# A change to a kernel

A Trainium2 kernel in raw Bass. Each change is traced through the code before it is run; then its result is given, and at the end why.

## The inputs

From the reference program:

~~~python
kernel_name = 'mk_xattn_ffn_d2_seqx_r8_a384c8'
~~~

The reference program's inputs, by name, type and shape:

~~~text
x: float32 [4, 256, 128]
ctx_1024: float32 [4, 64, 128]
L0_xattn_Wq: float32 [128, 128]
L0_xattn_bq: float32 [128]
L0_xattn_Wk: float32 [128, 128]
L0_xattn_bk: float32 [128]
L0_xattn_Wv: float32 [128, 128]
L0_xattn_bv: float32 [128]
L0_xattn_Wo: float32 [128, 128]
L0_xattn_bo: float32 [128]
L0_ffn_gate_w: float32 [8, 128]
L0_ffn_lb_bias: float32 [8]
L0_ffn_w1: float32 [8, 128, 128]
L0_ffn_w2: float32 [8, 128, 128]
L0_ffn_cfc: float32 [128, 128]
L0_ffn_cproj: float32 [128, 128]
L1_xattn_Wk1: float32 [16, 128, 8]
L1_xattn_Wv1: float32 [16, 128, 8]
L1_xattn_Wq1: float32 [16, 128, 8]
L1_xattn_Wo1: float32 [128, 128]
L1_xattn_bo1: float32 [128]
L1_xattn_Wk2: float32 [16, 128, 8]
L1_xattn_Wv2: float32 [16, 128, 8]
L1_xattn_Wq2: float32 [16, 128, 8]
L1_xattn_Wo2: float32 [128, 128]
L1_xattn_bo2: float32 [128]
L1_xattn_Wf: float32 [128, 128]
L1_xattn_bf: float32 [128]
L1_xattn_g1: float32 [128]
L1_xattn_b1: float32 [128]
L1_xattn_g2: float32 [128]
L1_xattn_b2: float32 [128]
L1_xattn_g3: float32 [128]
L1_xattn_b3: float32 [128]
L1_ffn_w_router: float32 [128, 8]
L1_ffn_w_up: float32 [7, 128, 512]
L1_ffn_w_gate: float32 [7, 128, 512]
L1_ffn_w_down: float32 [7, 512, 128]
L1_ffn_ws_up: float32 [128, 512]
L1_ffn_ws_gate: float32 [128, 512]
L1_ffn_ws_down: float32 [512, 128]
~~~

## The kernel

This version passes the check below. Parts that the changes do not touch are left out, as marked.

~~~python
from contextlib import ExitStack
import numpy as np
import concourse.bass as bass
import concourse.mybir as mybir
ALU = mybir.AluOpType
ACT = mybir.ActivationFunctionType
F32 = mybir.dt.float32
F16 = mybir.dt.float16
BF16 = mybir.dt.bfloat16
U32 = mybir.dt.uint32
I32 = mybir.dt.int32
AX_X = mybir.AxisListType.X
P = 128
B, S, SC = 4, 256, 64
H, D = 16, 8
G, T = 2, 4
GT = T * P
QUADS, SLOT = 4, 32
# ... lines 19 to 21 left out
DV = D + 1
# ... lines 23 to 27 left out
ROUTED, SPILL = 7, 3
TILES = ROUTED + SPILL
SLOTS = TILES * P
TILE_ORDER = [0, 1, 2, 7, 3, 4, 5, 8, 6, 9]
NOWHERE = 4096.0
PIECE = 3 * HID
# ... lines 34 to 41 left out
USED = [4 * P, E0 * P, 9 * P] + [PIECE] * E1
LAST = {0: 3, 1: 15, 2: 3}
GROUP_LEAD = 1.1
# ... lines 45 to 51 stand in the diff
    after = {}
    def chain(seq, *first):
        prev = list(first)
        for e in seq:
            after.setdefault(e, []).extend(prev)
            prev = [e]
        return prev[0]
    def also(e, *before):
        after[e].extend(before)
    ctx = chain([("split", 0), ("ctx",), ("bias",)])
    k0 = chain([("kblocks", 0, 0)], chain([("stack", "k0", 0, j) for j in range(2)], chain([("nat", "k0", 0)], ctx)))
    masks0 = chain([("masks0",)], ctx)
    masks1 = chain([("masks1",)], masks0)
# ... lines 65 to 72 left out
    def stack(name, g, *first):
        return chain([("stack", name, g, j) for j in range(QUADS)], chain([("nat", name, g)], *first))
    def attention(a, g, k, q):
        before, line = [k, q], []
# ... lines 77 to 85 left out
        for i, s in enumerate(line):
            chain([("scores", *s), plow(*s), ("pv", *s)])
            also(("scores", *s), ("negmax", a, s[1]), masks0)
            if i:
                for kind in ("scores", "pv"):
                    also((kind, *s), (kind, *line[i - 1]))
            if i >= 2:
                also(plow(*s), plow(*line[i - 2]))
# ... lines 94 to 100 stand in the diff
    def normed(name, g, *first):
        return chain([("turn", name, g)], ln(name, g, *first))
    def ln(name, g, *first):
# ... lines 104 to 115 left out
    def experts1(g, normed, turned):
        chain([("xsplit", g)], normed)
        gate = chain([("gate1", g), ("rank", g)], turned)
        spots = chain([("onehot", g)], gate, *[("back", 0, CH + TILES - 1)] * g)
# ... lines 120 to 125 stand in the diff
        line = [(g, k) for k in range(CH + TILES)]
        for i, s in enumerate(line):
            shared = i < CH
# ... lines 129 to 139 left out
                also(("up1", *s), *[(kind, g, tile // 4) for kind in ("sort_high", "sort_low")])
                also(("up1", *s), ("split_low", FIRST1 + 1 + tile if tile < ROUTED else PIECES - 1, 2))
                if i > CH:
                    also(("downr", *s), ("downr", *line[i - 1]))
                chain([("back", *s)], ("downr", *s), ("onehot_t", g, tile))
# ... lines 145 to 147 left out
    for g in range(G):
# ... lines 149 to 155 left out
        e = normed("x2", g, e)
        also(("ln_plain", "x2", g), ("vctx", 2))
        also(("turn", "x2", g), ("split_low", 2, 2))
# ... lines 159 to 165 stand in the diff
        e = attention(2, g, k2, e)
        e = normed("c", g, e)
        chain([("b3_add", g)], ("ln_plain", "x2", g))
# ... lines 169 to 175 left out
def plow(a, b, u):
# ... lines 177 to 180 left out
def spill_step(n):
    return (n // SPILL, CH + TILE_ORDER.index(ROUTED + n % SPILL))
def parts(e):
# ... lines 184 to 203 left out
        return [("dve", .6 if e[1] == 1 else .82)]
    if k == "up0":
        return [("pe", .87), ("act", 1.2), ("dve", .69)] if e[2] else [("pe", .65), ("act", .6), ("dve", .7)]
# ... lines 207 to 227 stand in the diff
    return 1 if e[0] in ("max", "scores", "up1", "gate0", "gate1", "rank") else len(parts(e)) - 1
# ... lines 229 to 235 stand in the diff
    stages = {e: parts(e) for e in after}
    behind, waiting = {e: [] for e in after}, {}
    for e, before in after.items():
# ... lines 239 to 245 left out
    for (kind, _), line in lines.items():
# ... lines 247 to 260 left out
    def longest(e):
        if e not in todo:
            whole, widest = sum(d + HOP for _, d in stages[e]), max(d for _, d in stages[e])
# ... lines 264 to 272 left out
    holder, bank, table = {}, {}, None
# ... lines 274 to 284 left out
    while open_:
        starts = []
        for e, s in open_:
# ... lines 288 to 290 left out
            needed = list(frees.get((e, s), ()))
# ... lines 292 to 294 left out
            if e[0] == "split" and e[1] >= 2:
                needed += [(("split_low", e[1] - 2, 2), 0)] if e[1] > 2 else [(("split", 0), 0)]
# ... lines 297 to 303 stand in the diff
            if engine == "pe":
                if len(banks(e)) < banks_of(e):
# ... lines 306 to 313 left out
        engine, held = stages[e][s]
# ... lines 315 to 347 left out
def build(nc, x, ctx, const, weights, down0, qkbias, rows, gates, places, spread, out):
    orders, _, bank = schedule()
    engines = ("pe", "act", "dve", "pool")
    nth = {}
    for kind in sorted({e[0] for n in engines for e in orders[n]}):
# ... lines 353 to 357 left out
    for g in range(G):
        scores = [e for e in orders["pe"] if e[0] == "scores" and group(e) == g]
        for i, e in enumerate(scores):
            buffer[e], buffer3[e[1:]] = i % 2, i % NPV
            if i >= 2:
                low = plow(*scores[i - 2][1:])
# ... lines 364 to 369 stand in the diff
    with ExitStack() as stk:
        def sb(name, shape, dt=F32):
            return stk.enter_context(nc.sbuf_tensor(name, shape, dt))
        def sem(name):
            return stk.enter_context(nc.semaphore(name))
# ... lines 375 to 379 left out
        earlier = sb("earlier", [P, P], BF16)
# ... lines 381 to 387 left out
        first_spill = sb("first_spill", [P, 8])
# ... lines 389 to 391 left out
        cmp8 = sb("cmp8", [P, 3, 8])
        ended = sb("ended", [P, 3])
        which = sb("which", [P, G, 4], I32)
# ... lines 395 to 404 left out
        X = sb("X", [P, G, T, P])
# ... lines 406 to 413 left out
        o_n = lnx
        tF = sb("tF", [P, G, GT])
        tH = sb("tH", [P, G, 2, GT], F16)
        tL = sb("tL", [P, G, 2, GT], F16)
# ... lines 418 to 423 left out
        VBX = [sb("VBXh", [P, 2, B, H // 2, 2 * DV], F16), sb("VBXl", [P, 2, B, H // 2, 2 * DV], F16)]
        VS = [sb("VSh", [P, G, T, H, DV], F16), sb("VSl", [P, G, T, H, DV], F16)]
        MX = sb("MX", [P, B, 2, H])
        MP = sb("MP", [P, B, 2, P], BF16)
        MT = sb("MT", [P, B, S], BF16)
        pr = sb("pr", [P, G, 2, GT])
# ... lines 430 to 436 stand in the diff
        i8 = sb("i8", [P, T, 8], U32)
        i8f = sb("i8f", [P, T, 8])
        sel = sb("sel", [P, 2, T, 8])
        r1 = sb("r1", [P, T, 1])
# ... lines 441 to 460 left out
        onehot = route[:].rearrange("p (t s) -> p t s", t=T)
        onehot_t = route[:].rearrange("p (s k) -> p s k", s=TILES)
        hid0 = [[pr[:, g, 0, :], pr[:, g, 1, :], prh[:, g, 0:2, :].rearrange("p a k -> p (a k)").bitcast(F32)] for g in range(G)]
        ps = [stk.enter_context(nc.psum_tensor(f"ps{i}", [P, GT], F32)) for i in range(8)]
        in_ctx, in_cst, in_x, in_small = sem("in_ctx"), sem("in_cst"), sem("in_x"), sem("in_small")
        in_w, in_wd0, out_done = [sem("in_w0"), sem("in_w1")], sem("in_wd0"), sem("out_done")
        zeroed, wpad_zero, xb_ready = sem("zeroed"), sem("wpad_zero"), sem("xb_ready")
        const_ready, bias_rows, bias_ready = sem("const_ready"), sem("bias_rows"), sem("bias_ready")
        ctx_turned, ctx_high, ctx_ready = sem("ctx_turned"), sem("ctx_high"), sem("ctx_ready")
        vctx_mm, vctx_ready = sem("vctx_mm"), sem("vctx_ready")
        w_high, w_ready = sem("w_high"), sem("w_ready")
        in_picks, nat_mm, nat_high, nat_ready = sem("in_picks"), sem("nat_mm"), sem("nat_high"), sem("nat_ready")
        stack_mm, stack_ready = sem("stack_mm"), sem("stack_ready")
# ... lines 474 to 480 stand in the diff
        sc_mm, pr_ready, prh_ready, pv_done = sem("sc_mm"), sem("pr_ready"), sem("prh_ready"), sem("pv_done")
# ... lines 482 to 489 stand in the diff
        spread_split, spread_mm, spread_ready = sem("spread_split"), sem("spread_mm"), sem("spread_ready")
        add_read = sem("add_read")
        in_slots, in_spill = sem("in_slots"), [sem("in_spill0"), sem("in_spill1")]
        routing_ready = sem("routing_ready")
        x_high, x_ready = sem("x_high"), sem("x_ready")
        sel_ready, rank_mm, which_ready, pos_ready = sem("sel_ready"), sem("rank_mm"), sem("which_ready"), sem("pos_ready")
        onehot_ready, sorted_high_mm, sorted_low_mm = sem("onehot_ready"), sem("sorted_high_mm"), sem("sorted_low_mm")
        sorted_high, sorted_low = sem("sorted_high"), sem("sorted_low")
        spots_mm, spots_ready, onehot_t_ready = sem("spots_mm"), sem("spots_ready"), sem("onehot_t_ready")
        downr_mm, y_high, y_ready, back_mm = sem("downr_mm"), sem("y_high"), sem("y_ready"), sem("back_mm")
        dve_step, act_step, pool_step = sem("dve_step"), sem("act_step"), sem("pool_step")
# ... lines 501 to 504 left out
        def consts(name, n):
            return cst[:, CONST[name]:CONST[name] + n]
# ... lines 507 to 514 left out
        LN = {"x0": (X, lnx, 1e-5, None), "x1": (X, lnx, 1e-5, None), "x2": (X, lni, 1e-5, None),
              "a": (act, lnx, 1e-6, ("g1", "b1")), "c": (act, lnx, 1e-6, ("g2", "b2")),
              "f": (act, act, 1e-6, ("g3", "b3")), "x3": (X, lnx, 1e-5, None)}
        TURN = {"x0": (lnx, 0), "o0": (o_n, 1), "x1": (lnx, 0), "x2": (lni, 0), "o1": (o_n, 1),
# ... lines 519 to 528 left out
        SCALE = [float(D) ** -0.5, float(S) ** -0.5, float(SC) ** -0.5]
# ... lines 530 to 532 left out
            return engine.tensor_tensor(prl[:, g, three, 0:width], pr[:, g, buffer[("scores",) + e[1:]], 0:width],
                                        prh[:, g, three, 0:width], ALU.subtract)
# ... lines 535 to 547 left out
        def _(sp):
# ... lines 549 to 560 left out
            sp.dma_start(rowb[:], rows.partition_broadcast(P)).then_inc(in_small, 16)
            sp.dma_start(wg[:], gates).then_inc(in_small, 16)
            piece(1)
            sp.dma_start(wd0[:], down0).then_inc(in_wd0, 16)
            for i in range(2, PIECES):
                piece(i)
            sp.wait_ge(vctx_mm, nth[("vctx", 2)])
            sp.wait_ge(nat_mm, nth[("nat", "k2", 0)])
            sp.dma_start(slots, places.partition_broadcast(P)).then_inc(in_slots, 16)
            sp.wait_ge(w_ready, nth_split[PIECES - 1])
            first = sum(USED[:FIRST1 + 1])
# ... lines 572 to 578 stand in the diff
                r = sp.value_load(which[0:1, g, n % SPILL:n % SPILL + 1], min_val=0, max_val=(ROUTED - 1) * PIECE)
                for a, w in enumerate((wh, wl)):
                    sp.dma_start(spill_w[n % 2][:, a, :], w[:, bass.ds(r + first, PIECE)]).then_inc(in_spill[n % 2], 16)
            for g in range(G):
                sp.wait_ge(add_read, nth[("add1", g, 1)])
                sp.dma_start(out.rearrange("(g t p) d -> p g t d", g=G, p=P)[:, g], X[:, g]).then_inc(out_done, 16)
            sp.wait_ge(out_done, 16 * G)
        @block.gpsimd
        def _(pool):
            step = [0]
            def link(ins):
                step[0] += 1
                ins.then_inc(pool_step, 1)
                pool.wait_ge(pool_step, step[0])
# ... lines 593 to 606 left out
            for e in orders["pool"]:
# ... lines 608 to 625 left out
                elif kind == "split_low":
# ... lines 627 to 630 left out
                    nc.gpsimd.tensor_tensor(wl[:, cols], wraw[:, i % 2, first:end], wh[:, cols],
                                            ALU.subtract).then_inc(w_ready, 1)
                elif kind == "lo1":
                    pool.wait_ge(hi1_ready, nth[("hi1",) + e[1:]])
                    make_hidden_low(nc.gpsimd, e).then_inc(lo1_ready, 1)
                elif kind == "xsplit":
                    g = e[1]
                    pool.wait_ge(x_high, n)
                    nc.gpsimd.tensor_tensor(xhl[g][:, 1], lnx[:, g], xhl[g][:, 0], ALU.subtract).then_inc(x_ready, 1)
                elif kind == "plow_pool":
                    pool.wait_ge(prh_ready, nth[("scores",) + e[1:]])
# ... lines 642 to 652 stand in the diff
                    pe.wait_ge(w_ready, nth_split[i])
                    split_seen[0] = i + 1
            def split_mm(o, a, b, start=True, stop=True, **kw):
# ... lines 656 to 659 left out
            for e in orders["pe"]:
                kind, n = e[0], nth[e]
                o = ps[bank[e][0]] if e in bank else None
                if kind == "ctx":
                    pe.wait_ge(in_ctx, 16)
                    take(bank[e][0], ctx_ready, 1)
                    for t in range(2):
                        mm = nc.tensor.transpose(o[:, t * P:(t + 1) * P], cx[:, t, :], ident)
# ... lines 668 to 673 stand in the diff
                        mm = split_mm(o[:, b * P:(b + 1) * P], both, weight(*WEIGHTS[f"v{e[1]}"]))
                    mm.then_inc(vctx_mm, 1)
                elif kind == "nat":
                    _, name, g = e
# ... lines 678 to 684 stand in the diff
                    take(bank[e][0], nat_ready, n)
                    biased = name in ("q0", "k0")
                    mm = split_mm(o[:, 0:width], weight(*WEIGHTS[name]), src, stop=not biased)
# ... lines 688 to 690 left out
                        mm = nc.tensor.matmul(o[:, 0:width], bsl[:, 0 if name == "q0" else 1, :], ones[:, 0:width],
                                              start=False, stop=True)
# ... lines 693 to 706 left out
                elif kind == "turn":
                    _, name, g = e
                    src = TURN[name][0]
                    if name[:1] == "o":
                        pe.wait_ge(o_ready, nth[("out_norm", int(name[1]), 2 * g + 1)])
# ... lines 712 to 730 stand in the diff
                    take(bank[e][0], max_read, n)
                    q0 = (b % 2) * S
                    if a != 1:
                        if u == 0:
                            pe.wait_ge(stack_ready, nth[("stack", f"q{a}", g, QUADS - 1)])
                            pe.wait_ge(kb_ready, nth[("kblocks", a, 0)])
# ... lines 737 to 765 left out
                elif kind == "scores":
# ... lines 767 to 772 left out
                    q0 = (b % 2) * S
# ... lines 774 to 794 left out
                elif kind == "pv":
                    _, a, b, u = e
                    g = b // 2
                    low = plow(a, b, u)
                    pe.wait_ge(prl_ready[low[0]], nth[low])
# ... lines 800 to 806 stand in the diff
                    if a != 1:
                        for i in range(2):
# ... lines 809 to 814 left out
                    else:
# ... lines 816 to 818 left out
                        v1 = [v[:, g, t0 + 1, u, :] for v in VS]
# ... lines 820 to 822 left out
                        mm = split_mm(o[:, c:c + DV], (ph[:, S:S + P], pl[:, S:S + P]), v1, start=False)
                    mm.then_inc(pv_done, 1)
                elif kind in ("gate0", "gate1"):
# ... lines 826 to 833 stand in the diff
                    mm.then_inc((g0_mm, g1_mm)[l], 1)
                elif kind == "spread":
# ... lines 836 to 866 left out
                elif kind == "up1":
                    _, g, k = e
                    up, gate, _ = expert_weights(g, k)
# ... lines 870 to 873 left out
                    else:
                        tile, spill = TILE_ORDER[k - CH], spill_of(g, k)
# ... lines 876 to 879 left out
                        pe.wait_ge(sorted_high, nth[("sort_high", g, tile // 4)])
                        pe.wait_ge(sorted_low, nth[("sort_low", g, tile // 4)])
# ... lines 882 to 960 left out
        def _(sc):
            step = [0]
            for e in orders["act"]:
                kind, n = e[0], nth[e]
                src = ps[bank[e][0]] if e in bank else None
                if kind == "ctx":
                    sc.wait_ge(ctx_turned, 1)
                    nc.scalar.copy(cxs[0][:], src[:, 0:B * SC]).then_inc(ctx_high, 1)
                elif kind == "nat":
                    _, name, g = e
                    high = natural(name, g)[0]
                    sc.wait_ge(nat_mm, n)
                    if name == "q1":
                        sc.wait_ge(stack_mm, nth[("stack", "k1", g, QUADS - 1)])
                    nc.scalar.copy(high, src[:, 0:high.shape[1]]).then_inc(nat_high, 1)
                elif kind == "stack":
                    sc.wait_ge(stack_mm, n)
                    nc.scalar.copy(stacked(*e[1:]), src[:]).then_inc(stack_ready, 1)
# ... lines 979 to 986 stand in the diff
                elif kind == "scores":
                    _, a, b, u = e
                    g = b // 2
                    sc.wait_ge(sc_mm, n)
                    if e in low_before:
                        kind_before, nth_before = low_before[e]
                        sc.wait_ge(prl_ready[kind_before], nth_before)
                    width = GT if a != 1 else S + P
                    nc.scalar.activation(pr[:, g, buffer[e], 0:width], src[:, 0:width], ACT.Exp,
                                         scale=SCALE[a]).then_inc(pr_ready, 1)
                    if e in nth_pv_before:
                        sc.wait_ge(pv_done, nth_pv_before[e])
# ... lines 999 to 1006 stand in the diff
                elif kind == "spread":
                    sc.wait_ge(spread_mm, n)
                    nc.scalar.copy(wspread[e[1]], src[0:64, :]).then_inc(spread_ready, 1)
                elif kind == "up0":
                    _, g, k, _ = e
                    sc.wait_ge(up_mm[0], n)
                    if k >= 2:
                        sc.wait_ge(hid_ready[0], nth[(kind, g, k - 2, 0)])
# ... lines 1015 to 1034 left out
                elif kind == "ln_plain":
                    _, name, g = e
                    from_, dst, _, _ = LN[name]
                    k = nth[("ln_stats", name, g)] - 1
                    sc.wait_ge(shift_ready, n)
                    for t in range(T):
                        ins = nc.scalar.activation(dst[:, g, t, :], from_[:, g, t, :], ACT.Identity, bias=shift[:, k, t:t + 1],
                                                   scale=rstd[:, k, t:t + 1])
# ... lines 1043 to 1062 left out
        def _(dve):
            step = [0]
            def link(ins):
                step[0] += 1
                ins.then_inc(dve_step, 1)
                dve.wait_ge(dve_step, step[0])
# ... lines 1069 to 1075 left out
            for e in orders["dve"]:
                kind, n = e[0], nth[e]
                src = ps[bank[e][0]] if e in bank else None
# ... lines 1079 to 1105 left out
                elif kind == "vctx":
# ... lines 1107 to 1115 left out
                    for half in range(2):
                        pp = slice(64 * half, 64 * half + 64)
                        from_ = v[pp, :].rearrange("p (be two d) -> p be two d", two=2, d=D)[:, :, half, :]
                        dst = [t[pp, e[1] // 2].rearrange("p b e (two d) -> p (b e) two d", two=2)[:, :, half, 0:D] for t in VBX]
# ... lines 1120 to 1122 left out
                elif kind == "nat":
                    high, low = natural(*e[1:])
                    dve.wait_ge(nat_high, n)
                    nc.vector.tensor_tensor(low, src[:, 0:low.shape[1]], high, ALU.subtract).then_inc(nat_ready, 1)
# ... lines 1127 to 1138 stand in the diff
                        dve.wait_ge(zeroed, 12)
                        dve.wait_ge(stack_ready, nth[("stack", "k1", b // 2, QUADS - 1)])
                        if b >= 2:
                            dve.wait_ge(sc_mm, nth[("scores", 1, b - 2, 15)])
                    else:
                        dve.wait_ge(zeroed, 2)
                        dve.wait_ge(stack_ready, nth[("stack", f"k{a}", 0, 1)])
                        if a == 2:
                            for b_ in range(B):
                                dve.wait_ge(sc_mm, nth[("scores", 0, b_, 3)])
# ... lines 1149 to 1177 left out
                elif kind == "ln_center":
                    _, name, g = e
                    from_, dst, _, affine = LN[name]
# ... lines 1181 to 1186 left out
                elif kind == "ln_norm":
                    _, name, g = e
                    from_, dst, _, affine = LN[name]
# ... lines 1190 to 1212 left out
                elif kind == "negmax":
# ... lines 1214 to 1217 left out
                    nc.vector.scalar_tensor_tensor(MP[:, b, :, H:2 * H], MX[:, b], -1.0, MP[:, b, :, 0:H], ALU.mult,
                                                   ALU.subtract).then_inc(neg_ready, 1)
                elif kind == "plow":
                    dve.wait_ge(prh_ready, nth[("scores",) + e[1:]])
                    make_low(nc.vector, e).then_inc(prl_ready[kind], 1)
                elif kind == "out_norm":
                    _, a, b = e
                    g = b // 2
                    dve.wait_ge(pv_done, nth[("pv", a, b, last_unit[a])])
                    v = ps[SHARED + g][:, 0:2 * H * DV].rearrange("p (q h d) -> p q h d", q=2, d=DV)
# ... lines 1228 to 1238 stand in the diff
                    y = src[:].rearrange("p (t d) -> p t d", t=T)
# ... lines 1240 to 1249 stand in the diff
                    elif name == "o2":
                        link(nc.vector.tensor_tensor(act[:, g], y, rows4("bo2"), ALU.add))
                        ins = nc.vector.tensor_scalar(act[:, g], act[:, g], 0.0, 2.0, ALU.max, ALU.mult)
                    else:
                        link(nc.vector.tensor_tensor(act[:, g], y, rows4("bf"), ALU.add))
                        ins = nc.vector.scalar_tensor_tensor(act[:, g], act[:, g], 0.0, lnx[:, g], ALU.max, ALU.add)
                    ins.then_inc(sq_read, 1)
                    dve.wait_ge(sq_read, n)
# ... lines 1258 to 1267 stand in the diff
                    for t in range(T):
                        ins = nc.vector.max_index(i8[:, t, :], m8[:, t, :], zz[:, t, :])
                    link(ins)
                    link(nc.vector.tensor_copy(i8f[:], i8[:]))
                    for k in range(2):
                        ins = nc.vector.tensor_tensor(sel[:, k], iota.unsqueeze(1).broadcast_to([P, T, 8]),
                                                      i8f[:, :, k:k + 1].broadcast_to([P, T, 8]), ALU.is_equal)
                    link(ins)
                    link(nc.vector.tensor_tensor(sel[:, 0], sel[:, 0], sel[:, 1], ALU.add))
                    dve.wait_ge(g0_exp, n)
                    link(nc.vector.tensor_scalar(zz[:], ex[:], 1.0, None, ALU.add))
                    link(nc.vector.reciprocal(zz[:], zz[:]))
                    link(nc.vector.tensor_tensor(zz[:], zz[:], sel[:, 0], ALU.mult))
                    link(nc.vector.tensor_reduce(r1[:], zz[:], AX_X, ALU.add))
                    link(nc.vector.tensor_scalar(r1[:], r1[:], 1e-6, None, ALU.add))
                    link(nc.vector.reciprocal(r2[:], r1[:]))
                    nc.vector.tensor_tensor(wt[:, g], zz[:], r2[:].broadcast_to([P, T, 8]), ALU.mult).then_inc(g0_ready, 1)
                    dve.wait_ge(g0_ready, n)
# ... lines 1286 to 1295 stand in the diff
                    link(nc.vector.tensor_tensor(zz[:], ex[:], r2[:].broadcast_to([P, T, 8]), ALU.mult))
                    for t in range(T):
# ... lines 1298 to 1307 left out
                    nc.vector.tensor_scalar(wtop[:, g, :].unsqueeze(2), m8[:, :, 0:1], 2.0, None, ALU.mult).then_inc(g1_ready, 1)
                    dve.wait_ge(g1_ready, n)
                elif kind == "rank":
# ... lines 1311 to 1314 left out
                    link(nc.vector.tensor_tensor(cmp3[:], counts.unsqueeze(2).broadcast_to([P, 8, 3]),
                                                 consts("over", 3).unsqueeze(1).broadcast_to([P, 8, 3]), ALU.is_gt))
                    link(nc.vector.tensor_reduce(needs[:], cmp3[:], AX_X, ALU.add))
# ... lines 1318 to 1331 stand in the diff
                    link(nc.vector.tensor_reduce(pos[:].unsqueeze(2), zz[:], AX_X, ALU.add))
                    if n > 1:
# ... lines 1334 to 1339 stand in the diff
                        dve.wait_ge(back_mm, (n - 1) * TILES)
                    for t in range(T):
                        ins = nc.vector.tensor_scalar(onehot[:, t, :], slots, pos[:, t:t + 1], None, ALU.is_equal)
                    ins.then_inc(onehot_ready, 1)
                elif kind == "onehot_t":
                    _, g, s = e
                    dve.wait_ge(spots_ready, nth[("spots", g)])
# ... lines 1347 to 1405 left out
def _pack(inputs):
# ... lines 1407 to 1442 left out
    down0 = np.concatenate([f["L0_ffn_w2"].transpose(2, 0, 1).reshape(P, -1), f["L0_ffn_cproj"].T], axis=1)
# ... lines 1444 to 1451 left out
    spread = np.zeros((P, 2, 2, QUADS, P), np.float16)
    for row in range(P):
        head, d = divmod(row, D)
        for which, slots in enumerate((((0, 1), (2,)), ((0, 2), (1,)))):
# ... lines 1456 to 1478 left out
~~~

## The check

Each version is built for the chip and then run in the instruction-level simulator with its race detector on. The run must end, and the outputs must be finite and agree with the reference within bounds. A version can fail by a data race, a semaphore race, a deadlock, NaN or inf, wrong values, a read of memory that it has not written, or a refusal by the build. The simulator fills memory that was never written with NaN and refuses most reads of bytes that still belong to an earlier tile. The race detector takes semaphore waits and drains, with what follows from them, as order. Queue order serves between TensorE's matmuls and transposes, except in the row-tile case below; on another engine it does not order a compute instruction's write after an earlier compute instruction's read, whatever the distance. It also counts as data races, when nothing orders them, two engines on one PSUM bank and 32-partition quadrant, reads included; two matmuls from different row tiles of one tiling mode into one bank and quadrant; and two Pool instructions in which different Q7 cores both read or both write the same 16 partitions, the cores being counted from each operand's start partition. A wait on an engine's compute instruction covers its earlier compute instructions. Most reads of SBUF or PSUM bytes last written under another tensor's name are refused, padding included.

## Change 1, to the kernel above

~~~diff
--- before.py
+++ after.py
@@ -45,7 +45,7 @@
 TABLE_LOAD = 1.3
 LOAD = 5.0
 ARRIVES = {"ctx": 4.5, ("split", 0): 5.5, "split": 14.0, ("ln_stats", "x0"): 8.0, "bo_add": 10.0, "kbs_zero": 7.0}
-PRESSING = {'add0': 214, 'add1': -540, 'b3_add': -124, 'back': 211, 'bias': 104, 'bo_add': -101, 'ctx': 136, 'down0': 130, 'down1': -346, 'downr': 1609, 'gate0': 359, 'gate1': 878, 'hi1': -17, 'kblocks': 1011, 'kbs_zero': -574, 'ln_center': 235, 'ln_norm': -42, 'ln_plain': 882, 'ln_pow': 694, 'ln_stats': 695, 'lo1': 990, 'masks0': -180, 'masks1': 13, 'max': 108, 'nat': 745, 'negmax': 1082, 'onehot': -128, 'onehot_t': -914, 'out_norm': 871, 'plow': 962, 'plow_pool': -340, 'pv': 253, 'rank': 1267, 'scores': 108, 'sort_high': -100, 'sort_low': 38, 'split': -31, 'split_low': -1573, 'spots': -649, 'spread': 1033, 'square': 744, 'stack': 121, 'turn': 682, 'up0': 150, 'up1': -357, 'vctx': 249, 'xsplit': -146}
+PRESSING = {'add0': 214, 'add1': -540, 'b3_add': -124, 'back': 211, 'bias': 104, 'bo_add': -101, 'ctx': 136, 'down0': 130, 'down1': -346, 'downr': 1609, 'gate0': 359, 'gate1': 878, 'hi1': -17, 'kblocks': 1011, 'kbs_zero': -574, 'ln_center': 235, 'ln_norm': -42, 'ln_plain': 882, 'ln_pow': 694, 'ln_stats': 695, 'lo1': 990, 'masks0': -180, 'masks1': 13, 'max': 108, 'nat': 745, 'negmax': 1082, 'onehot': -128, 'onehot_t': -914, 'out_norm': 871, 'plow': 962, 'plow_pool': -340, 'pv': 253, 'rank': 1267, 'scores': 108, 'sort_high': -100, 'sort_low': 38, 'split': -31, 'split_low': -1573, 'spots': -649, 'spread': 1033, 'square': 744, 'stack': 121, 'turn': 682, 'up0': 150, 'up1': -357, 'v1': 600, 'spill': 100, 'vctx': 249, 'xsplit': -146}
 SHARED = 6
 HOP = 0.17
 def steps():
@@ -94,7 +94,7 @@
             if s[2] == LAST[a]:
                 chain([("out_norm", a, s[1])], ("pv", *s))
             if s[2] == 0:
-                also(("pv", *s), ("square", "v1", g) if a == 1 else ("vctx", a))
+                also(("pv", *s), ("v1", "v1", g) if a == 1 else ("vctx", a))
                 if s[1] % 2:
                     also(("pv", *s), ("out_norm", a, s[1] - 1))
         return chain([("turn", f"o{a}", g), ("square", f"o{a}", g)], ("out_norm", a, 2 * g + 1))
@@ -120,6 +120,9 @@
         for j in range(3):
             for kind in ("sort_high", "sort_low"):
                 chain([(kind, g, j)], spots, ("xsplit", g))
+        chain([("spill", g)], gate, *[("spill", 0)] * g)
+        if g:
+            also(("rank", 1), ("spill", 0))
         chain([("spots", g)], gate)
         for s in range(TILES):
             chain([("onehot_t", g, s)], ("spots", g), *[(kind, g, j) for kind in ("sort_high", "sort_low") for j in range(3)])
@@ -159,7 +162,7 @@
         k = stack("k1", g, e)
         q = stack("q1", g, e)
         also(("nat", "q1", g), ("nat", "k1", g))
-        chain([("square", "v1", g)], e)
+        chain([("v1", "v1", g)], e)
         e = attention(1, g, k, q)
         e = normed("a", g, e)
         e = stack("q2", g, e, k2)
@@ -207,21 +210,21 @@
     return {"up1": [("pe", 1.35), ("act", .6), ("dve", .69)],
             "down0": [("pe", 1.)], "add0": [("dve", .7)], "spread": [("dve", .4), ("pe", .4), ("act", .6)], "down1": [("pe", .67)],
             "split_low": [("pool", 1.25)], "plow_pool": [("pool", .95 if e[1:2] == (1,) else 1.22)],
-            "lo1": [("pool", 1.17)], "xsplit": [("act", .6), ("pool", 1.2)], "rank": [("pe", .5), ("dve", 3.7)],
-            "onehot": [("dve", 2.4)], "sort_high": [("pe", .87), ("act", .6)], "sort_low": [("pe", .87), ("dve", .7)],
+            "lo1": [("pool", 1.17)], "xsplit": [("act", .6), ("pool", 1.2)], "rank": [("pe", .5), ("dve", 2.6)],
+            "onehot": [("dve", 2.2)], "spill": [("dve", 1.2)], "sort_high": [("pe", .87), ("act", .6)], "sort_low": [("pe", .87), ("dve", .7)],
             "spots": [("pe", .25), ("act", .6)], "onehot_t": [("dve", .42)],
             "downr": [("pe", .72), ("act", .29), ("dve", .3)], "back": [("pe", .52)],
-            "turn": [("pe", .95), ("act", .6), ("dve", 1.7 if e[1:2] in (("x1",), ("x3",)) else .69)], "square": [("pe", .8), ("dve", .69 if e[1:2] == ("o0",) else 1.45)],
-            "negmax": [("dve", .6), ("pe", .3), ("act", .4)], "pv": [("pe", .3)], "out_norm": [("dve", .9)],
+            "turn": [("pe", .95), ("act", 1.2 if e[1:2] in (("x1",), ("x3",)) else .6), ("dve", .69)], "v1": [("pe", .8), ("act", .65), ("dve", .69)], "square": [("pe", .8), ("dve", .69 if e[1:2] == ("o0",) else 1.45)],
+            "negmax": [("dve", .6), ("pe", .3), ("act", .4)], "pv": [("pe", .3)], "out_norm": [("dve", .78)],
             "hi1": [("act", .62)], "add1": [("dve", 1.1 if e[2:] == (1,) else .7)], "ln_stats": [("dve", 1.28)],
-            "gate0": [("pe", 1.), ("dve", 4.2)], "gate1": [("pe", .9), ("dve", 3.7)],
+            "gate0": [("pe", 1.), ("dve", 4.0)], "gate1": [("pe", .9), ("dve", 3.5)],
             "ctx": [("pe", .9), ("act", .4), ("dve", 2.4)], "vctx": [("pe", .7), ("dve", 2.2 if e[1:] == (0,) else 1.8)], "bias": [("dve", .7)],
             "masks0": [("dve", .6)], "b3_add": [("pool", 1.27)], "ln_pow": [("pool", 1.5)], "masks1": [("dve", 1.4)], "kbs_zero": [("pool", 3.6)], "bo_add": [("pool", 1.2)]}[k]
 def group(e):
     if e[0] in ("kblocks", "max", "negmax", "scores", "plow", "plow_pool", "pv", "out_norm"):
         return e[2] // 2
     if e[0] in ("gate0", "gate1", "spread", "up0", "up1", "hi1", "lo1", "down0", "down1", "add0", "add1", "bo_add", "b3_add",
-                "xsplit", "rank", "onehot", "sort_high", "sort_low", "spots", "onehot_t", "downr", "back"):
+                "xsplit", "rank", "onehot", "sort_high", "sort_low", "spots", "onehot_t", "downr", "back", "spill"):
         return e[1]
     return e[2] if e[0] != "split_low" and len(e) > 2 else 0
 def reader(e):
@@ -229,7 +232,7 @@
 def banks_of(e):
     if e[0] == "up1" or e[0] == "up0" and e[2]:
         return 2
-    return int(e[0] in ("max", "scores", "up0", "ctx", "vctx", "nat", "stack", "turn", "square", "negmax", "gate0", "gate1",
+    return int(e[0] in ("max", "scores", "up0", "ctx", "vctx", "nat", "stack", "turn", "square", "v1", "negmax", "gate0", "gate1",
                         "spread", "rank", "sort_high", "sort_low", "spots", "downr"))
 def schedule():
     after = steps()
@@ -297,7 +300,7 @@
                 fetched = end.get(needed[-1], 0.0) + LOAD
             if e[0] == "up1" and s == 0 and spill_of(*e[1:]) is not None:
                 n = spill_of(*e[1:])
-                needed += [(("rank", e[1]), 1)] + [(("downr", *spill_step(n - 2)), 0)] * (n >= 2)
+                needed += [(("spill", e[1]), 0)] + [(("downr", *spill_step(n - 2)), 0)] * (n >= 2)
                 fetched = max([end.get(k, 0.0) for k in needed]) + 2 * LOAD
             if e[0] == "downr" and s == 1 and e[2] - CH >= 4:
                 needed += [(("back", e[1], e[2] - 4), 0)]
@@ -364,6 +367,8 @@
                 low_before[e] = low[0], nth[low]
             if i >= NPV:
                 nth_pv_before[e] = nth[("pv",) + scores[i - NPV][1:]]
+    whole = [e[1:] for e in orders["act"] if e[0] == "turn" and e[1] in ("x1", "x3")]
+    WHOLE = {e: i + 1 for i, e in enumerate(whole)}
     nth_split = [1 + 3 * i for i in range(PIECES)]
     def down_before(g, k):
         return (down_mm[1], nth[("down1", g, k)]) if k < CH else (downr_mm, nth[("downr", g, k)])
@@ -430,7 +435,6 @@
         prh = sb("prh", [P, G, NPV, GT], F16)
         prl = sb("prl", [P, G, NPV, GT], F16)
         rec = sb("rec", [P, 2, H])
-        lg = sb("lg", [P, T, 8])
         zz = sb("zz", [P, T, 8])
         ex = sb("ex", [P, T, 8])
         m8 = sb("m8", [P, T, 8])
@@ -474,7 +478,7 @@
         ln_stat, ln_rstd, ln_done = sem("ln_stat"), sem("ln_rstd"), sem("ln_done")
         shift_ready, plain_done, b3_added = sem("shift_ready"), sem("plain_done"), sem("b3_added")
         centered = sem("centered")
-        turn_mm, turn_first, turn_ready = sem("turn_mm"), sem("turn_first"), sem("turn_ready")
+        turn_mm, turn_high, turn_whole, turn_ready = sem("turn_mm"), sem("turn_high"), sem("turn_whole"), sem("turn_ready")
         kb_ready = sem("kb_ready")
         max_mm, max_read, neg_ready = sem("max_mm"), sem("max_read"), sem("neg_ready")
         neg_mm, negT_ready = sem("neg_mm"), sem("negT_ready")
@@ -482,8 +486,9 @@
         prl_ready = {"plow": sem("prl_ready"), "plow_pool": sem("prl_ready_pool")}
         o_ready = sem("o_ready")
         sq_mm, sq_read = sem("sq_mm"), sem("sq_read")
-        g0_mm, g0_lg, g0_exp, g0_ready = sem("g0_mm"), sem("g0_lg"), sem("g0_exp"), sem("g0_ready")
-        g1_mm, g1_lg, g1_sub, g1_exp, g1_ready = sem("g1_mm"), sem("g1_lg"), sem("g1_sub"), sem("g1_exp"), sem("g1_ready")
+        v1_mm, v1_high, v1_read = sem("v1_mm"), sem("v1_high"), sem("v1_read")
+        g0_mm, g0_exp, g0_ready = sem("g0_mm"), sem("g0_exp"), sem("g0_ready")
+        g1_mm, g1_sub, g1_exp, g1_ready = sem("g1_mm"), sem("g1_sub"), sem("g1_exp"), sem("g1_ready")
         up_mm, act_ready, hid_ready, down_mm = (
             [sem(f"{name}{l}") for l in range(2)] for name in ("up_mm", "act_ready", "hid_ready", "down_mm"))
         hi1_ready, lo1_ready, added0 = sem("hi1_ready"), sem("lo1_ready"), sem("added0")
@@ -572,7 +577,7 @@
             for n in range(SPILL * G):
                 g, k = spill_step(n)
                 if n % SPILL == 0:
-                    sp.wait_ge(which_ready, nth[("rank", g)])
+                    sp.wait_ge(which_ready, nth[("spill", g)])
                 if n >= 2:
                     g_, k_ = spill_step(n - 2)
                     sp.wait_ge(downr_mm, nth[("downr", g_, k_)])
@@ -642,11 +647,13 @@
                     make_low(nc.gpsimd, e).then_inc(prl_ready[kind], 1)
         @block.tensor
         def _(pe):
-            emptied = {}
+            emptied, also_emptied = {}, {}
             split_seen = [0]
             def take(b, read_signal, value):
                 if b in emptied:
                     pe.wait_ge(*emptied[b])
+                if b in also_emptied:
+                    pe.wait_ge(*also_emptied.pop(b))
                 emptied[b] = (read_signal, value)
             def need_piece(i):
                 if i + 1 > split_seen[0]:
@@ -668,6 +675,7 @@
                     mm.then_inc(ctx_turned, 1)
                 elif kind == "vctx":
                     need_piece(WEIGHTS[f"v{e[1]}"][0])
+                    pe.wait_ge(ctx_ready, 3)
                     take(bank[e][0], vctx_ready, n)
                     for b in range(B):
                         both = [v[:, b, :, :].rearrange("p a k -> p (a k)") for v in cxt]
@@ -678,7 +686,7 @@
                     need_piece(WEIGHTS[name][0])
                     if name in ("k0", "k2"):
                         src, width = cxs, B * SC
-                        pe.wait_ge(ctx_ready, 3)
+                        pe.wait_ge(ctx_ready, 1)
                     else:
                         src, width = [tH[:, g, 0, :], tL[:, g, 0, :]], GT
                         pe.wait_ge(turn_ready, nth[("turn", STACK_OF[name], g)])
@@ -712,19 +720,21 @@
                     else:
                         pe.wait_ge(plain_done if name[0] == "x" else ln_done, nth[(norm_kind(name), name, g)])
                     take(bank[e][0], turn_ready, n)
+                    if name in ("x1", "x3"):
+                        also_emptied[bank[e][0]] = (turn_whole, WHOLE[name, g])
                     for t in range(T):
                         mm = nc.tensor.transpose(o[:, t * P:(t + 1) * P], src[:, g, t, :], ident)
                     mm.then_inc(turn_mm, 1)
-                elif kind == "square":
+                elif kind in ("square", "v1"):
                     _, name, g = e
                     slot = 1 if name[:1] == "o" else 0
                     need_piece(WEIGHTS[name][0])
                     pe.wait_ge(turn_ready, nth[("turn", {"v1": "x2", "f": "c"}.get(name, name), g)])
-                    take(bank[e][0], sq_read, n)
+                    take(bank[e][0], sq_read if kind == "square" else v1_read, n)
                     for t in range(T):
                         tt = slice(t * P, (t + 1) * P)
                         mm = split_mm(o[:, tt], (tH[:, g, slot, tt], tL[:, g, slot, tt]), weight(*WEIGHTS[name]))
-                    mm.then_inc(sq_mm, 1)
+                    mm.then_inc(sq_mm if kind == "square" else v1_mm, 1)
                 elif kind == "max":
                     _, a, b, u = e
                     g = b // 2
@@ -800,7 +810,7 @@
                     if u == 0:
                         take(bank[e][0], o_ready, nth[("out_norm", a, b)])
                         if a == 1:
-                            pe.wait_ge(sq_read, nth[("square", "v1", g)])
+                            pe.wait_ge(v1_read, nth[("v1", "v1", g)])
                         else:
                             pe.wait_ge(vctx_ready, a // 2 + 1)
                     ph, pl = prh[:, g, buffer3[e[1:]], :], prl[:, g, buffer3[e[1:]], :]
@@ -826,8 +836,8 @@
                     g = e[1]
                     l = 0 if kind == "gate0" else 1
                     pe.wait_ge(in_small, 32)
-                    pe.wait_ge(turn_first, nth[("turn", "x1" if l == 0 else "x3", g)])
-                    take(bank[e][0], (g0_lg, g1_lg)[l], n)
+                    pe.wait_ge(turn_whole, WHOLE["x1" if l == 0 else "x3", g])
+                    take(bank[e][0], (g0_ready, g1_sub)[l], n)
                     for t in range(T):
                         mm = nc.tensor.matmul(o[:, t * 8:(t + 1) * 8], tF[:, g, t * P:(t + 1) * P], wg[:, l, :],
                                               start=True, stop=True)
@@ -979,8 +989,14 @@
                 elif kind == "turn":
                     _, name, g = e
                     sc.wait_ge(turn_mm, n)
-                    dst = tF[:, g, :] if name in ("x1", "x3") else tH[:, g, TURN[name][1], :]
-                    nc.scalar.copy(dst, src[:]).then_inc(turn_first, 1)
+                    nc.scalar.copy(tH[:, g, TURN[name][1], :], src[:]).then_inc(turn_high, 1)
+                    if name in ("x1", "x3"):
+                        nc.scalar.copy(tF[:, g, :], src[:]).then_inc(turn_whole, 1)
+                elif kind == "v1":
+                    g = e[2]
+                    sc.wait_ge(v1_mm, n)
+                    sc.wait_ge(zeroed, 10)
+                    nc.scalar.copy(VS[0][:, g, :, :, 0:D], src[:].rearrange("p (t h d) -> p t h d", t=T, d=D)).then_inc(v1_high, 1)
                 elif kind == "negmax":
                     sc.wait_ge(neg_mm, n)
                     nc.scalar.copy(MT[:, e[2], :], src[:, 0:S]).then_inc(negT_ready, 1)
@@ -999,8 +1015,11 @@
                     nc.scalar.activation(prh[:, g, buffer3[e[1:]], 0:width], src[:, 0:width], ACT.Exp,
                                          scale=SCALE[a]).then_inc(prh_ready, 1)
                 elif kind == "gate0":
-                    sc.wait_ge(g0_lg, n)
-                    nc.scalar.activation(ex[:], lg[:], ACT.Exp, scale=-1.0).then_inc(g0_exp, 1)
+                    sc.wait_ge(g0_mm, n)
+                    if n > 1:
+                        sc.wait_ge(g0_ready, n - 1)
+                    nc.scalar.activation(ex[:].rearrange("p t x -> p (t x)"), src[:, 0:8 * T], ACT.Exp,
+                                         scale=-1.0).then_inc(g0_exp, 1)
                 elif kind == "gate1":
                     sc.wait_ge(g1_sub, n)
                     nc.scalar.activation(ex[:], zz[:], ACT.Exp).then_inc(g1_exp, 1)
@@ -1127,12 +1146,8 @@
                 elif kind == "turn":
                     _, name, g = e
                     slot = TURN[name][1]
-                    dve.wait_ge(turn_first, n)
-                    whole = src[:]
-                    if name in ("x1", "x3"):
-                        whole = tF[:, g, :]
-                        link(nc.vector.tensor_copy(tH[:, g, slot, :], whole))
-                    nc.vector.tensor_tensor(tL[:, g, slot, :], whole, tH[:, g, slot, :], ALU.subtract).then_inc(turn_ready, 1)
+                    dve.wait_ge(turn_high, n)
+                    nc.vector.tensor_tensor(tL[:, g, slot, :], src[:], tH[:, g, slot, :], ALU.subtract).then_inc(turn_ready, 1)
                 elif kind == "kblocks":
                     _, a, b = e
                     if a == 1:
@@ -1228,11 +1243,14 @@
                     if n > 1:
                         dve.wait_ge(o_ready, n - 1)
                     link(nc.vector.reciprocal(rec[:], v[:, :, :, D]))
-                    for q in range(2):
-                        ins = nc.vector.tensor_tensor(
-                            o_n[:, g, 2 * (b % 2) + q, :].rearrange("p (h d) -> p h d", d=D), v[:, q, :, 0:D],
-                            rec[:, q, :].unsqueeze(2).broadcast_to([P, H, D]), ALU.mult)
-                    ins.then_inc(o_ready, 1)
+                    q0 = 2 * (b % 2)
+                    nc.vector.tensor_tensor(o_n[:, g, q0:q0 + 2, :].rearrange("p q (h d) -> p q h d", d=D), v[:, :, :, 0:D],
+                                            rec[:].unsqueeze(3).broadcast_to([P, 2, H, D]), ALU.mult).then_inc(o_ready, 1)
+                elif kind == "v1":
+                    g = e[2]
+                    dve.wait_ge(v1_high, n)
+                    v = src[:].rearrange("p (t h d) -> p t h d", t=T, d=D)
+                    nc.vector.tensor_tensor(VS[1][:, g, :, :, 0:D], v, VS[0][:, g, :, :, 0:D], ALU.subtract).then_inc(v1_read, 1)
                 elif kind == "square":
                     _, name, g = e
                     dve.wait_ge(sq_mm, n)
@@ -1240,10 +1258,6 @@
                     if name == "o0":
                         dve.wait_ge(xb_ready, nth[("bo_add", g)])
                         ins = nc.vector.tensor_tensor(X[:, g], y, act[:, g], ALU.add)
-                    elif name == "v1":
-                        v = src[:].rearrange("p (t h d) -> p t h d", t=T, d=D)
-                        link(nc.vector.tensor_copy(VS[0][:, g, :, :, 0:D], v))
-                        ins = nc.vector.tensor_tensor(VS[1][:, g, :, :, 0:D], v, VS[0][:, g, :, :, 0:D], ALU.subtract)
                     elif name == "o1":
                         link(nc.vector.tensor_tensor(act[:, g], y, rows4("bo1"), ALU.add))
                         ins = nc.vector.scalar_tensor_tensor(act[:, g], act[:, g], 0.0, lni[:, g], ALU.max, ALU.add)
@@ -1258,10 +1272,8 @@
                 elif kind == "gate0":
                     g = e[1]
                     dve.wait_ge(g0_mm, n)
-                    nc.vector.tensor_copy(lg[:].rearrange("p t x -> p (t x)"), src[:, 0:8 * T]).then_inc(g0_lg, 1)
-                    dve.wait_ge(g0_lg, n)
                     lb = rowb[:, len(ROWS) * P:len(ROWS) * P + 8]
-                    link(nc.vector.tensor_tensor(zz[:], lg[:], lb.unsqueeze(1).broadcast_to([P, T, 8]), ALU.add))
+                    link(nc.vector.tensor_tensor(zz[:], src[:, 0:8 * T].rearrange("p (t x) -> p t x", t=T), lb.unsqueeze(1).broadcast_to([P, T, 8]), ALU.add))
                     for t in range(T):
                         ins = nc.vector.max(m8[:, t, :], zz[:, t, :])
                     link(ins)
@@ -1286,10 +1298,9 @@
                 elif kind == "gate1":
                     g = e[1]
                     dve.wait_ge(g1_mm, n)
-                    nc.vector.tensor_copy(lg[:].rearrange("p t x -> p (t x)"), src[:, 0:8 * T]).then_inc(g1_lg, 1)
-                    dve.wait_ge(g1_lg, n)
-                    link(nc.vector.tensor_reduce(r1[:], lg[:], AX_X, ALU.max))
-                    nc.vector.tensor_tensor(zz[:], lg[:], r1[:].broadcast_to([P, T, 8]), ALU.subtract).then_inc(g1_sub, 1)
+                    logits = src[:, 0:8 * T].rearrange("p (t x) -> p t x", t=T)
+                    link(nc.vector.tensor_reduce(r1[:], logits, AX_X, ALU.max))
+                    nc.vector.tensor_tensor(zz[:], logits, r1[:].broadcast_to([P, T, 8]), ALU.subtract).then_inc(g1_sub, 1)
                     dve.wait_ge(g1_exp, n)
                     link(nc.vector.tensor_reduce(r1[:], ex[:], AX_X, ALU.add))
                     link(nc.vector.reciprocal(r2[:], r1[:]))
@@ -1318,14 +1329,9 @@
                     link(nc.vector.tensor_tensor(pairs[:], consts("before", 64).rearrange("p (a b) -> p a b", a=8),
                                                  needs[:].unsqueeze(1).broadcast_to([P, 8, 8]), ALU.mult))
                     link(nc.vector.tensor_reduce(first_spill[:], pairs[:], AX_X, ALU.add))
-                    nc.vector.tensor_tensor(cmp8[:, :, 0:7], first_spill[:, 1:8].unsqueeze(1).broadcast_to([P, 3, 7]),
-                                            consts("nth", 3).unsqueeze(2).broadcast_to([P, 3, 7]), ALU.is_le)
                     link(nc.vector.scalar_tensor_tensor(jump[:], first_spill[:], float(P), consts("jump", 8), ALU.mult, ALU.add))
-                    nc.vector.tensor_reduce(ended[:], cmp8[:, :, 0:7], AX_X, ALU.add)
                     link(nc.vector.scalar_tensor_tensor(zz[:], before, float(P), jump[:].unsqueeze(1).broadcast_to([P, T, 8]),
                                                         ALU.is_ge, ALU.mult))
-                    link(nc.vector.tensor_scalar(ended[:], ended[:], float(ROUTED - 1), None, ALU.min))
-                    nc.vector.tensor_scalar(which[:, g, 0:3], ended[:], float(PIECE), None, ALU.mult).then_inc(which_ready, 1)
                     link(nc.vector.tensor_tensor(zz[:], zz[:], before, ALU.add))
                     link(nc.vector.tensor_tensor(zz[:], zz[:], consts("home", 8).unsqueeze(1).broadcast_to([P, T, 8]), ALU.add))
                     link(nc.vector.tensor_tensor(zz[:], zz[:], selb[:], ALU.mult))
@@ -1334,6 +1340,13 @@
                         dve.wait_ge(spots_mm, n - 1)
                     nc.vector.tensor_copy(pos16[:], pos[:]).then_inc(pos_ready, 1)
                     dve.wait_ge(pos_ready, n)
+                elif kind == "spill":
+                    g = e[1]
+                    link(nc.vector.tensor_tensor(cmp8[:, :, 0:7], first_spill[:, 1:8].unsqueeze(1).broadcast_to([P, 3, 7]),
+                                                 consts("nth", 3).unsqueeze(2).broadcast_to([P, 3, 7]), ALU.is_le))
+                    link(nc.vector.tensor_reduce(ended[:], cmp8[:, :, 0:7], AX_X, ALU.add))
+                    nc.vector.tensor_scalar(which[:, g, 0:3], ended[:], float(ROUTED - 1), float(PIECE), ALU.min,
+                                            ALU.mult).then_inc(which_ready, 1)
                 elif kind == "onehot":
                     dve.wait_ge(in_slots, 16)
                     if n > 1:
~~~

### Trace

1. The hunks, in order.
- `PRESSING` gains `v1` and `spill`.
- `steps()`: `("square","v1",g)` becomes `("v1","v1",g)`, `("spill", g)` is new, and `rank 1` follows `spill 0`.
- `parts`, `group` and `banks_of` get new entries; `up1` of a spill tile follows `spill`.
- `WHOLE` numbers the x1 and x3 turns in ACT order.
- The buffer `lg` goes. Semaphores `turn_high`, `turn_whole`, `v1_mm`, `v1_high`, `v1_read` come; `turn_first`, `g0_lg`, `g1_lg` go.
- SP waits `which_ready` by the count of `spill`.
- PE: `take` gains `also_emptied`; `vctx` waits `ctx_ready` 3 and `nat` k0/k2 waits 1; `v1` gets its own counts; the gates wait `turn_whole` and are released by `g0_ready` or `g1_sub`.
- ACT: `turn` copies to `tH`, then for x1/x3 to `tF`; `v1` writes `VS[0]`; `gate0` takes the exponential straight from PSUM.
- DVE: `turn` subtracts from `src[:]`; `out_norm` becomes one multiply; `v1` writes `VS[1]`; the gates read logits in PSUM; `rank` loses the `which` chain, which moves to `spill`.

2. Schedule graph. `("spill", g)` follows `gate`, which is the value returned by `chain([("gate1", g), ("rank", g)], turned)`, so rank g. For g=1 it also follows `spill 0`, and `rank 1` follows `spill 0`. The order is rank 0, spill 0, rank 1, spill 1, with no edge back to rank 0. Is there a cycle with `up1`? `up1` follows `spill`, which follows rank and, for g=1, `spill 0`. The printed lines show none. `parts` has a stage list for both new kinds, and `group` returns `e[2]` for `("v1","v1",g)`.

3. `ctx_ready`. `nat` k0 reads `cxs`, and now waits 1 instead of 3. `vctx` reads `cxt` and waits 3 itself. The bank of `ctx` is given back on `take(bank[e][0], ctx_ready, 1)`, so the first increment follows the PSUM read that yields the low half. The DVE lines that raise `ctx_ready` are left out; what is printed is consistent with increment 1 covering both halves of `cxs`.

4. `v1`. PE: `take(..., v1_read)`, then `v1_mm`. ACT waits `v1_mm` n and `zeroed` 10, reads the bank, writes `VS[0]` and raises `v1_high`. DVE waits `v1_high` n, then reads the bank and `VS[0]`, and writes `VS[1]`. Could ACT and DVE be on the bank together? No: `dve.wait_ge(v1_high, n)` stands between, and ACT has no second read of it. `pv` waits `v1_read`, which follows both writes. For n=2 the `VS` half is that of g=1, so nothing is overwritten. `sq_mm` and `sq_read` are counted by `nth` over the remaining squares on both sides.

5. `turn`, first x1 trip. PE transposes four blocks into the bank, 512 fp32 columns on 128 partitions, and raises `turn_mm`. ACT: `sc.wait_ge(turn_mm, n)`, then `nc.scalar.copy(tH..., src[:]).then_inc(turn_high, 1)`, then `nc.scalar.copy(tF[:, g, :], src[:]).then_inc(turn_whole, 1)`. DVE: `dve.wait_ge(turn_high, n)`, then `tensor_tensor(tL..., src[:], tH..., ALU.subtract)`. Is there an order between the second ACT copy and the DVE subtract? DVE waits on `turn_high` only, which is raised by the first copy. ACT waits for nothing between its copies, neither `turn_ready` nor anything else. So once `turn_high` is n, ACT reads the bank for `tF` and DVE reads the same bank for `tL`, on all four quadrants, unordered. The previous code had DVE read `tF` in SBUF for these names, so that only ACT was on the bank.

6. Does a pair of reads matter? The Trainium skill's PSUM page states that ACT and DVE on one bank and quadrant at once raise `PSUM_COLLISION`, reads against reads included, and that colliding readers mostly get wrong data. The check counts reads too. This is a fault on every schedule, since no semaphore joins the two, and it recurs for x3 and both values of g.

7. The release of that bank. `emptied` waits `turn_ready` and `also_emptied` waits `turn_whole` with `WHOLE[name, g]`, 1 to 4 in ACT order. The next PE write therefore follows both readers. That guards write after read, and does nothing for the two readers against each other.

8. `gate0`, n=1. ACT waits `g0_mm` 1 and runs `activation(ex, src[:, 0:8 * T], ACT.Exp, scale=-1.0)`. DVE waits `g0_mm` 1 and runs `tensor_tensor(zz, src[:, 0:8 * T]..., lb, ADD)`. Both are released by the same increment, both read 32 columns of one bank on all partitions. The first wait of DVE on ACT, `dve.wait_ge(g0_exp, n)`, comes after the max and index chain. ACT waits on DVE only for `g0_ready`, n-1. So this is a second unordered pair. `ex` itself is guarded for n=2 by `g0_ready` 1.

9. `gate1`. DVE alone reads the logits: reduce, `link`, then subtract with `g1_sub`. ACT reads `zz` in SBUF. The bank goes back on `g1_sub`, after both reads. `r1` is ordered by `link`. One PSUM tensor input each, which DVE may take. This one is clean.

10. `out_norm`. `v[:, :, :, 0:D]` is [P,2,16,8] and `rec[:].unsqueeze(3)` broadcasts to the same shape; the output is rows q0 and q0+1 of `o_n`, q0 being 0 or 2. Only `v` is in PSUM. Steps 144 and 9 merge to 32 by 9, and the output is contiguous, so the shapes agree.

11. `spill`. `first_spill` is written under a `link` in `rank`, so the read is ordered, and `cmp8` and `ended` are linked before their readers. The last instruction reads `ended` without a link; `ended` is rewritten in `spill 1` after the links of `rank 1`, and a wait on an engine's compute instruction covers its earlier compute instructions. `which[:, g]` differs per g, and SP waits `which_ready` g+1. `rank 1` overwrites `first_spill` only after the linked compare of `spill 0`.

12. Weighing. Steps 5 and 8 each give two engines reading one PSUM bank and quadrant with nothing to order them, certain on every schedule. Nothing printed points to a cycle, a refused operand or an unwritten read ahead of them. The left-out `ctx` lines are a small remaining doubt. The forecast is a data race, at the x1 turn or the first `gate0`.

Verdict before the run: it fails with a data race (chance of passing: 4 in 100).

### Result

The version failed with a data race.

~~~text
PsumBankConflict: PSUM bank conflict (core 0): DVE READ(ps0) and the earlier Activation READ(ps0) both use PSUM bank 0, partitions 0-31, and nothing orders them: the earlier instruction is Activation instruction #71 and engine DVE is only synchronized with Activation instructions through #70.
Prior Instruction I-4844 : ACT TensorCopy out=[dt.float32@tF_set:[[1024, 128], [1, 512]]] in=[dt.float32@ps0_set:[[512, 128], [1, 512]]]  update:S[turn_whole]++1
Current Instruction I-5948 : DVE TensorTensor wait:S[turn_high]>=5 out=[dt.float16@tL_set:[[2048, 128], [1, 512]]] in=[dt.float32@ps0_set:[[512, 128], [1, 512]], dt.float16@tH_set:[[2048, 128], [1, 512]]] op=AluOpType.subtract  update:S[turn_ready]++1
~~~

## Trying a fix

Step 5 found it: DVE's I-5948, waiting `turn_high` 5, and ACT's `tF` copy I-4844, instruction #71 against a sync through #70, read ps0 unordered. DVE needs `turn_whole`. Step 8's `gate0` pair needs an order too: ACT after DVE also orders `ex` behind earlier DVE readers.

~~~diff
--- before.py
+++ after.py
@@ -488,5 +488,5 @@
         sq_mm, sq_read = sem("sq_mm"), sem("sq_read")
         v1_mm, v1_high, v1_read = sem("v1_mm"), sem("v1_high"), sem("v1_read")
-        g0_mm, g0_exp, g0_ready = sem("g0_mm"), sem("g0_exp"), sem("g0_ready")
+        g0_mm, g0_added, g0_exp, g0_ready = sem("g0_mm"), sem("g0_added"), sem("g0_exp"), sem("g0_ready")
         g1_mm, g1_sub, g1_exp, g1_ready = sem("g1_mm"), sem("g1_sub"), sem("g1_exp"), sem("g1_ready")
         up_mm, act_ready, hid_ready, down_mm = (
@@ -1017,6 +1017,5 @@
                 elif kind == "gate0":
                     sc.wait_ge(g0_mm, n)
-                    if n > 1:
-                        sc.wait_ge(g0_ready, n - 1)
+                    sc.wait_ge(g0_added, n)
                     nc.scalar.activation(ex[:].rearrange("p t x -> p (t x)"), src[:, 0:8 * T], ACT.Exp,
                                          scale=-1.0).then_inc(g0_exp, 1)
@@ -1148,4 +1147,6 @@
                     slot = TURN[name][1]
                     dve.wait_ge(turn_high, n)
+                    if name in ("x1", "x3"):
+                        dve.wait_ge(turn_whole, WHOLE[name, g])
                     nc.vector.tensor_tensor(tL[:, g, slot, :], src[:], tH[:, g, slot, :], ALU.subtract).then_inc(turn_ready, 1)
                 elif kind == "kblocks":
@@ -1274,5 +1275,7 @@
                     dve.wait_ge(g0_mm, n)
                     lb = rowb[:, len(ROWS) * P:len(ROWS) * P + 8]
-                    link(nc.vector.tensor_tensor(zz[:], src[:, 0:8 * T].rearrange("p (t x) -> p t x", t=T), lb.unsqueeze(1).broadcast_to([P, T, 8]), ALU.add))
+                    nc.vector.tensor_tensor(zz[:], src[:, 0:8 * T].rearrange("p (t x) -> p t x", t=T),
+                                            lb.unsqueeze(1).broadcast_to([P, T, 8]), ALU.add).then_inc(g0_added, 1)
+                    dve.wait_ge(g0_added, n)
                     for t in range(T):
                         ins = nc.vector.max(m8[:, t, :], zz[:, t, :])
~~~

`turn_whole` rises right after `turn_high` with no wait between, so DVE's added wait cannot close a cycle. `g0_added` rises where the old `g0_lg` did, and `g0_ready` still covers both readers for the bank's release. One semaphore is added. The remaining risk is a fault hidden so far, in `ctx_ready` 1 for k0 and k2, whose DVE lines are left out, or in the reordered schedule. Chance of passing: 86 in 100.

The patched version passed the check.

The run confirms the patched version in the simulator; it was not run on a chip. It does not prove either of the two added orders alone. The patch cures both overlaps: the `tL` subtract follows the `tF` copy, and the exponential follows the add. It gives up ACT and DVE working at once there. With DVE waiting `turn_whole`, `turn_ready` implies it, so `also_emptied` could go. The `ctx_ready` counts the forecast doubted raised no fault.

## Why change 1 failed

The rule that decides the case is in the stated check: two engines on one PSUM bank and quadrant, reads included, need an order. Before the change DVE read `tF` in SBUF after `turn_first` for x1 and x3. In `gate0` only DVE read the bank, to fill `lg`, and both engines then read the logits from `lg`.

A chip would probably be harmed too (not run): the `tF` copy comes next in the ACT queue, with no wait, after the `tH` copy whose end releases the DVE read, so the two are likely to overlap.

The trace in hindsight. The forecast was right. Step 5 decided it, and step 6 gave the rule for reads.

The second fault, in step 8, was real by the code but is not the one that the first run reported. The patched version mends it with `g0_added`.

Step 3 rested on the left-out `ctx` lines; the patched version keeps those waits and passed. Step 8 called `ex` guarded by `g0_ready` alone and did not test `gate1`'s DVE reads of `ex` against a later `gate0` activation. In the patched version `sc.wait_ge(g0_added, n)` orders that activation after every DVE read ahead of the add, so the question is closed without the schedule.

To carry over. When a consumer's read moves from an SBUF copy back to the PSUM bank, check that a wait on one side or the other orders it with every other engine's access to the same bank and quadrant, including one issued after the instruction that raises the semaphore. A wait that frees the bank for the next writer does not separate its two readers.
